# A change to a kernel

A Trainium2 kernel in Tile for eight cores. Each change is traced through the code before it is run; then its result is given, and at the end why.

## The inputs

From the reference program:

~~~python
kernel_name = 'mk_seq_postln_d1_jaxref_r4_fb3145'
~~~

The reference program's inputs, by name, type and shape, before any split over the cores:

~~~text
L0_attn_hidden_states: bfloat16 [8, 2048, 256]
L0_attn_in_proj_w: bfloat16 [1024, 256]
L0_attn_conv1d_w: bfloat16 [512, 4]
L0_attn_conv1d_b: bfloat16 [512]
L0_attn_x_proj_w: bfloat16 [48, 512]
L0_attn_dt_proj_w: bfloat16 [512, 16]
L0_attn_dt_proj_b: bfloat16 [512]
L0_attn_A_log: bfloat16 [512, 16]
L0_attn_D_param: bfloat16 [512]
L0_attn_out_proj_w: bfloat16 [256, 512]
L0_ffn_gate_w: bfloat16 [8, 256]
L0_ffn_ln_w: bfloat16 [256]
L0_ffn_ln_b: bfloat16 [256]
L0_ffn_fc1s: bfloat16 [8, 1024, 256]
L0_ffn_b1s: bfloat16 [8, 1024]
L0_ffn_fc2s: bfloat16 [8, 256, 1024]
L0_ffn_b2s: bfloat16 [8, 256]
~~~

## The kernel

This version passes the check below.

~~~python
from concourse import mybir
import concourse.bass as bass
from concourse.libnrt import PhysicalAddress, get_dma_mask_from_physical, logical_to_physical_core_id
from concourse.masks import make_identity
from concourse.kernels.custom_comms.mesh import tile_mesh_allgather_device, tile_mesh_alltoall_device
F32 = mybir.dt.float32
BF = mybir.dt.bfloat16
I32 = mybir.dt.int32
AF = mybir.ActivationFunctionType
OP = mybir.AluOpType
AX = mybir.AxisListType
ET = mybir.EngineType
PSUM = bass.MemoryType.PSUM
DRAM = bass.MemoryType.DRAM
L, DM, DI, NS = 2048, 256, 512, 16
T = 1024
NCH = T // 128
NE, FF, CAP = 8, 1024, 32
KTOP = 2048.0
EPS = 1e-5
NTH = 7
BASE, SIZE = (0, 12), (12, 4)
GROUPS = [list(range(8))]
def input_shard_spec():
    return {"L0_attn_hidden_states": (("core_a", "core_b", "hbm"), None, None)}
def kernel(tc, ins, outs):
    nc = tc.nc
    I = {k[3:]: v for k, v in ins.items()}
    hid = I["attn_hidden_states"][0]
    with tc.tile_pool(name="const", bufs=1) as cp, tc.tile_pool(name="dram", bufs=1, space=DRAM) as dp:
        ident = cp.tile([128, 128], BF, name="ident")
        make_identity(nc, ident[:])
        xr = cp.tile([128, 16, 264], F32, name="xr")
        yb = cp.tile([128, 16, 256], BF, name="yb")
        st = cp.tile([128, 16, 2], F32, name="st")
        qv = cp.tile([128, 16, 8], F32, name="qv")
        sc = cp.tile([128, 16, 8], F32, name="sc")
        se = cp.tile([128, 8, 16], F32, name="se")
        gsb = cp.tile([128, 8], F32, name="gsb")
        ones = cp.tile([128, 128], BF, name="ones")
        nc.vector.memset(ones[:], 1.0)
        mhalf = cp.tile([128, NCH], F32, name="mhalf")
        nc.gpsimd.memset(mhalf[:], -0.5)
        def rsqrt(out, v):
            n = out.shape[1]
            nc.gpsimd.tensor_scalar(out, v, EPS, None, OP.add)
            nc.gpsimd.tensor_tensor(out, out, mhalf[:, 0:n].unsqueeze(2), OP.pow)
        iot = cp.tile([128, CAP, 8], BF, name="iot")
        nc.gpsimd.iota(iot[:], [[1, CAP], [0, 8]], base=0, channel_multiplier=0, allow_small_or_imprecise_dtypes=True)
        tri = cp.tile([128, 128], BF, name="tri")
        nc.gpsimd.affine_select(tri[:], ones[:], pattern=[[1, 128]], compare_op=OP.is_gt, fill=0.0, base=0, channel_multiplier=-1)
        onef = cp.tile([128, 128], F32, name="onef")
        nc.gpsimd.memset(onef[:], 1.0)
        jt, j78, kt, th0, dt8 = (cp.tile([128, NTH], F32, name=k) for k in ("jt", "j78", "kt", "th0", "dt8"))
        for j in range(NTH):
            nc.gpsimd.memset(jt[:, j:j + 1], j + 1.0)
            nc.gpsimd.memset(j78[:, j:j + 1], (j + 1.0) * 7.0 / 8.0)
            nc.gpsimd.memset(kt[:, j:j + 1], 16384.0 - (KTOP if j < 4 else 2 * KTOP))
            nc.gpsimd.memset(th0[:, j:j + 1], 8.0 ** -(j + 1))
            nc.gpsimd.memset(dt8[:, j:j + 1], 8.0 ** -(j + 1) - (8.0 ** -(j + 2) if j < NTH - 1 else 0.0))
        fc1d = dp.tile([8, 128, 2, 1024], BF, name="fc1d")
        fc2d = dp.tile([8, 128, 8, 256], BF, name="fc2d")
        def ln1(h):
            sl = slice(h * NCH, (h + 1) * NCH)
            m, v = st[:, sl, 0:1], st[:, sl, 1:2]
            q, w1, q2, nb, q22, nb2 = (qv[:, sl, i:i + 1] for i in range(6))
            V = nc.vector
            B3 = [128, NCH, 8]
            lt = sc[:, sl, :]
            V.tensor_tensor(lt, gsb[:].unsqueeze(1).broadcast_to(B3), m.broadcast_to(B3), OP.mult)
            V.tensor_tensor(lt, xr[:, sl, 256:264], lt, OP.subtract)
            V.tensor_tensor(lt, lt, q.broadcast_to(B3), OP.mult)
            V.tensor_reduce(w1, lt, AX.X, OP.max)
            V.tensor_tensor(lt, lt, w1.broadcast_to(B3), OP.subtract)
            nc.scalar.activation(lt, lt, AF.Exp)
            if h == 0:
                yield
            V.tensor_reduce(w1, lt, AX.X, OP.add)
            V.reciprocal(w1, w1)
            if h == 0:
                yield
            V.tensor_tensor(se[:, :, sl].rearrange("p e c -> p c e"), lt, w1.broadcast_to(B3), OP.mult)
            nc.scalar.copy(lt, se[:, :, sl].rearrange("p e c -> p c e"))
            yield
            V.tensor_tensor(w1, q, q, OP.mult)
            V.tensor_tensor(w1, w1, v, OP.mult)
            rsqrt(w1, w1)
            yield
            yield
            yield
            V.tensor_tensor(q2, q, w1, OP.mult)
            V.scalar_tensor_tensor(nb, m, -1.0, q2, OP.mult, OP.mult)
            V.tensor_scalar(q22, q, 2.0, None, OP.mult)
            V.scalar_tensor_tensor(nb2, m, -1.0, q22, OP.mult, OP.mult)
            yield
            for c in range(h * NCH, (h + 1) * NCH):
                nc.scalar.activation(yb[:, c, :], xr[:, c, 0:256], AF.Identity, bias=qv[:, c, 3:4], scale=qv[:, c, 2:3])
                nc.scalar.activation(xr[:, c, 0:256], xr[:, c, 0:256], AF.Identity, bias=qv[:, c, 5:6], scale=qv[:, c, 4:5])
                yield
        with tc.tile_pool(name="mw", bufs=1) as mw, \
             tc.tile_pool(name="mm", bufs=2) as mm, \
             tc.tile_pool(name="mps", bufs=2, space=PSUM) as ps, \
             tc.tile_pool(name="yps", bufs=1, space=PSUM) as yps:
            winT = mw.tile([128, 2, 1024], BF, name="winT")
            nc.sync.dma_start_transpose(out=winT[:, :, 0:512], in_=I["attn_in_proj_w"][0:512, :])
            hTs = []
            for h in range(2):
                hT = mm.tile([128, 2, T], BF, name="hT")
                hTs.append(hT)
            nc.sync.dma_start_transpose(out=hTs[0][:], in_=hid[0:T, :])
            nc.sync.dma_start_transpose(out=winT[:, :, 512:1024], in_=I["attn_in_proj_w"][512:1024, :])
            xpT = mw.tile([128, 4, 48], BF, name="xpT")
            nc.sync.dma_start_transpose(out=xpT[:], in_=I["attn_x_proj_w"][:, :])
            wo = mw.tile([128, 4, 272], BF, name="wo")
            nc.sync.dma_start_transpose(out=wo[:, :, 0:256], in_=I["attn_out_proj_w"][:, :])
            nc.sync.dma_start_transpose(out=hTs[1][:], in_=hid[T:2 * T, :])
            cwb = mw.tile([128, 4, 4], BF, name="cwb")
            nc.scalar.dma_start(out=cwb[:], in_=I["attn_conv1d_w"].rearrange("(t p) k -> p t k", p=128))
            vb = mw.tile([128, 3, 4], BF, name="vb")
            with nc.allow_non_contiguous_dma(reason="small vectors"):
                for i, k in enumerate(("attn_conv1d_b", "attn_dt_proj_b", "attn_D_param")):
                    nc.scalar.dma_start(out=vb[:, i, :], in_=I[k].rearrange("(t p) -> p t", p=128))
            dtwn = mw.tile([128, 4, 16], BF, name="dtwn")
            nc.scalar.dma_start(out=dtwn[:], in_=I["attn_dt_proj_w"].rearrange("(t p) k -> p t k", p=128))
            alb = mw.tile([128, 4, 16], BF, name="alb")
            nc.scalar.dma_start(out=alb[:], in_=I["attn_A_log"].rearrange("(t p) k -> p t k", p=128))
            gwn = mw.tile([8, 256], BF, name="gwn")
            nc.scalar.dma_start(out=gwn[:], in_=I["ffn_gate_w"][:, :])
            won = mm.tile([128, 2, 1024], BF, name="wst", bufs=1)[:, :, 0:512]
            nc.scalar.dma_start(out=won, in_=I["attn_out_proj_w"].rearrange("(k p) d -> p k d", p=128))
            cwf = mw.tile([128, 4, 4], F32, name="cwf")
            nc.vector.tensor_copy(cwf[:], cwb[:])
            dgw = mw.tile([128, 4, 4, 128], BF, name="dgw")
            for d in range(1, 4):
                for k in range(4):
                    nc.vector.tensor_scalar(dgw[:, d, k, :], ident[:], cwf[:, d, k:k + 1], None, OP.mult)
            vf = mw.tile([128, 3, 4], F32, name="vf")
            nc.vector.tensor_copy(vf[:], vb[:])
            negA = mw.tile([128, 4, 16], F32, name="negA")
            nc.scalar.activation(negA[:], alb[:], AF.Exp)
            nc.vector.tensor_scalar(negA[:], negA[:], -1.0, None, OP.mult)
            dgD = mw.tile([128, 4, 128], BF, name="dgD")
            dtwT = mw.tile([16, 512], BF, name="dtwT")
            gT = mw.tile([128, 2, 8], BF, name="gT")
            xcar = mw.tile([128, 4, 3], BF, name="xcar")
            hcar = mw.tile([128, 64], F32, name="hcar")
            crow = [dp.tile([16, T], BF, name=f"crow{h}") for h in range(2)]
            def warm_up():
                warm = ps.tile([128, 512], F32, name="warm", tag="misc")
                for i in range(40):
                    nc.tensor.matmul(warm[:, 0:128], ident[:], ident[:], start=True, stop=True)
            def setup_small():
                tp = ps.tile([128, 512], BF, name="tp", tag="misc")
                for d in range(4):
                    nc.tensor.transpose(tp[0:16, d * 128:(d + 1) * 128], dtwn[:, d, :], ident[:])
                nc.vector.tensor_copy(dtwT[:], tp[0:16, 0:512])
            def setup_gate():
                for k in range(4):
                    nc.gpsimd.tensor_scalar(dgw[:, 0, k, :], ident[:], cwf[:, 0, k:k + 1], None, OP.mult)
                for d in range(4):
                    nc.gpsimd.tensor_scalar(dgD[:, d, :], ident[:], vf[:, 2, d:d + 1], None, OP.mult)
                tp = ps.tile([128, 512], BF, name="tp", tag="misc")
                for k in range(2):
                    nc.tensor.transpose(tp[:, k * 8:(k + 1) * 8], gwn[:, k * 128:(k + 1) * 128], ident[0:8, 0:8])
                nc.vector.tensor_copy(gT[:], tp[:, 0:16].rearrange("p (k e) -> p k e", k=2))
                tg = ps.tile([128, 512], F32, name="tg", tag="misc")
                for d in range(4):
                    for k in range(2):
                        nc.tensor.matmul(tg[:, d * 8:(d + 1) * 8], won[:, k, d * 128:(d + 1) * 128], gT[:, k, :], start=(k == 0), stop=(k == 1))
                for k in range(2):
                    nc.tensor.matmul(tg[:, 32:40], ones[:], gT[:, k, :], start=(k == 0), stop=(k == 1))
                nc.vector.tensor_copy(wo[:, :, 256:264], tg[:, 0:32].rearrange("p (k e) -> p k e", k=4))
                nc.vector.tensor_copy(gsb[:], tg[:, 32:40])
            S = {}
            def proj(wide, fill, evac):
                if wide:
                    p = ps.tile([128, T], F32, name="bu")
                    for nb in range(2):
                        fill(p[:, nb * 512:(nb + 1) * 512], nb)
                    evac(p[:], slice(0, T))
                else:
                    for nb in range(2):
                        p = ps.tile([128, 512], F32, name="p", tag="misc")
                        fill(p[:], nb)
                        evac(p[:], slice(nb * 512, (nb + 1) * 512))
                        if nb == 0:
                            yield 0
            def prologue(h):
                hT = hTs[h]
                direct = h == 0
                A = nc.scalar
                xpre = mm.tile([128, 4, T + 4], BF, name="xpre", bufs=1)
                if h == 0:
                    nc.vector.memset(xpre[:, :, 0:3], 0.0)
                else:
                    A.copy(xpre[:, :, 0:3], xcar[:])
                for et in range(4):
                    def fill(p, nb):
                        for k in range(2):
                            nc.tensor.matmul(p, winT[:, k, et * 128:(et + 1) * 128], hT[:, k, nb * 512:(nb + 1) * 512], start=(k == 0), stop=(k == 1))
                    def evac(p, sl):
                        A.copy(xpre[:, et, 3 + sl.start:3 + sl.stop], p)
                    yield from proj(direct, fill, evac)
                    if not direct:
                        yield 0
                if h == 0:
                    nc.vector.tensor_copy(xcar[:], xpre[:, :, T:T + 3])
                us, szs, deltas, xdts, dgB = [], [], [], [], []
                def do_conv(d):
                    u = mm.tile([128, T], BF, name="u", bufs=7)
                    us.append(u)
                    def fill(p, nb):
                        for k in range(4):
                            nc.tensor.matmul(p, dgw[:, d, k, :], xpre[:, d, k + nb * 512:k + nb * 512 + 512], start=(k == 0), stop=(k == 3))
                    def evac(p, sl):
                        A.activation(u[:, sl], p, AF.Silu if direct else AF.Identity, bias=vf[:, 0, d:d + 1])
                    yield from proj(direct, fill, evac)
                def conv_by_taps(d):
                    u = mm.tile([128, T], BF, name="u", bufs=7)
                    us.append(u)
                    acc = mm.tile([128, T], F32, name="dA", bufs=4)
                    nc.vector.tensor_scalar(acc[:], xpre[:, d, 0:T], cwf[:, d, 0:1], vf[:, 0, d:d + 1], OP.mult, OP.add)
                    for k in range(1, 4):
                        nc.vector.scalar_tensor_tensor(acc[:], xpre[:, d, k:k + T], cwf[:, d, k:k + 1], acc[:], OP.mult, OP.add)
                    return u, acc
                def do_z(d):
                    sz = mm.tile([128, T], BF, name="sz", bufs=6)
                    szs.append(sz)
                    def fill(p, nb):
                        for k in range(2):
                            nc.tensor.matmul(p, winT[:, k, 512 + d * 128:512 + (d + 1) * 128], hT[:, k, nb * 512:(nb + 1) * 512], start=(k == 0), stop=(k == 1))
                    def evac(p, sl):
                        A.copy(sz[:, sl], p)
                    yield from proj(False, fill, evac)
                def silus(ts):
                    for t in ts:
                        A.activation(t[:], t[:], AF.Silu)
                if direct:
                    setup_small()
                    u, acc = conv_by_taps(0)
                    for d in range(1, 4):
                        yield from do_conv(d)
                        if d == 1:
                            A.activation(u[:], acc[:], AF.Silu)
                else:
                    for d in range(3):
                        yield from do_conv(d)
                        yield (0, 0, 42)[d]
                    silus(us[0:2])
                    yield 0
                    yield from do_conv(3)
                    yield 46
                    silus(us[2:4])
                    yield 47
                xd = mm.tile([48, T], BF, name="xd", bufs=1)
                def fill(p, nb):
                    for d in range(4):
                        nc.tensor.matmul(p[0:48, :], xpT[:, d, :], us[d][:, nb * 512:(nb + 1) * 512], start=(d == 0), stop=(d == 3))
                def evac(p, sl):
                    if h == 0:
                        for nb in range(2):
                            nc.vector.tensor_copy(xd[:, nb * 512:(nb + 1) * 512], p[0:48, nb * 512:(nb + 1) * 512])
                    else:
                        A.copy(xd[:, sl], p[0:48, :])
                yield from proj(direct, fill, evac)
                if not direct:
                    yield 0
                nc.sync.dma_start(out=crow[h][:], in_=xd[32:48, :])
                bt = mm.tile([128, NCH, 16, 2], BF, name="bt", bufs=2)
                p = ps.tile([128, 512], F32, name="p", tag="misc")
                for c in range(NCH):
                    for d in range(4):
                        nc.tensor.matmul(p[:, c * 16:(c + 1) * 16], us[d][:, c * 128:(c + 1) * 128], xpT[:, d, 16:32], start=(d == 0), stop=(d == 3))
                A.copy(bt[:], p[:, 0:NCH * 16].rearrange("p (c n) -> p c n", n=16).unsqueeze(3).broadcast_to([128, NCH, 16, 2]))
                if not direct:
                    yield 0
                def do_dt(d, now=False):
                    dl = mm.tile([128, T], F32, name="dl", bufs=6)
                    deltas.append(dl)
                    def fill(p, nb):
                        nc.tensor.matmul(p, dtwT[:, d * 128:(d + 1) * 128], xd[0:16, nb * 512:(nb + 1) * 512], start=True, stop=True)
                    def evac(p, sl):
                        A.activation(dl[:, sl], p, AF.Softplus if now else AF.Identity, bias=vf[:, 1, d:d + 1])
                    yield from proj(now, fill, evac)
                def first_xdt():
                    xdt = mm.tile([128, T], BF, name="xdt")
                    nc.vector.tensor_tensor(xdt[:], deltas[0][:], us[0][:], OP.mult)
                    xt = mm.tile([128, NCH, 128], BF, name="xt", bufs=6)
                    tp = ps.tile([128, NCH, 128], BF, name="tp", tag="misc")
                    for c in range(NCH):
                        nc.tensor.transpose(tp[:, c, :], xdt[:, c * 128:(c + 1) * 128], ident[:])
                    nc.vector.tensor_copy(xt[:], tp[:])
                    xdts.append(xt)
                part = {}
                def do_xdt(d, q):
                    if q == 0:
                        part[d] = mm.tile([128, T], BF, name="xdt")
                    sl = slice(q * T // 4, (q + 1) * T // 4)
                    nc.gpsimd.tensor_tensor(part[d][:, sl], deltas[d][:, sl], us[d][:, sl], OP.mult)
                    if q == 3:
                        xt = mm.tile([128, NCH, 128], BF, name="xt", bufs=6)
                        nc.sync.dma_start_transpose(out=xt[:], in_=part.pop(d)[:])
                        xdts.append(xt)
                def do_dgB(n):
                    t = mm.tile([128, NCH, 128], BF, name="dgB", bufs=17)
                    D4 = [128, NCH, 64, 2]
                    nc.vector.tensor_tensor(t[:].rearrange("p c (t i) -> p c t i", i=2), ident[:].rearrange("p (t i) -> p t i", i=2).unsqueeze(1).broadcast_to(D4), bt[:, :, n, :].unsqueeze(2).broadcast_to(D4), OP.mult)
                    dgB.append(t)
                S[h] = (us, szs, deltas, xdts, dgB, do_dgB, do_xdt)
                def plus(ds):
                    for d in ds:
                        A.activation(deltas[d][:], deltas[d][:], AF.Softplus)
                if direct:
                    yield from do_dt(0, True)
                    do_dgB(0)
                    first_xdt()
                    do_dgB(1)
                    yield 1
                    yield from do_dt(1)
                    yield 0
                    setup_gate()
                    yield 0
                    plus([1])
                    yield 6
                    yield from do_z(0)
                    yield 0
                    yield from do_z(1)
                    yield 11
                    silus(szs[0:2])
                    yield 13
                    yield from do_dt(2)
                    yield 0
                    yield from do_dt(3)
                    yield 17
                    plus([2, 3])
                    yield 20
                    yield from do_z(2)
                    yield 0
                    yield from do_z(3)
                    yield 25
                    silus(szs[2:4])
                else:
                    yield from do_dt(0)
                    yield 0
                    yield from do_dt(1)
                    yield 55
                    plus([0, 1])
                    yield 57
                    yield from do_z(0)
                    yield 0
                    yield from do_z(1)
                    yield 62
                    silus(szs[0:2])
                    yield 64
                    yield from do_dt(2)
                    yield 0
                    yield from do_dt(3)
                    yield 78
                    plus([2, 3])
                    yield 82
                    yield from do_z(2)
                    yield 0
                    yield from do_z(3)
                    yield 88
                    silus(szs[2:4])
            def outproj(h, c, ozs, p):
                hT = hTs[h]
                sl = slice(c * 128, (c + 1) * 128)
                for k in range(2):
                    nc.tensor.matmul(p[:, k * 128:(k + 1) * 128], hT[:, k, sl], ident[:], start=(k == 0), stop=False)
                for k in range(2):
                    nc.tensor.matmul(p[:, 256:264], hT[:, k, sl], gT[:, k, :], start=False, stop=False)
                for d in range(4):
                    nc.tensor.matmul(p[:, 0:264], ozs[d][:, sl], wo[:, d, 0:264], start=False, stop=(d == 3))
            def outproj0():
                junk = mm.tile([128, 256], BF, name="junk", bufs=1)
                for c in range(NCH):
                    p = ps.tile([128, 512], F32, name="p", tag="misc")
                    outproj(0, c, OZ[0], p)
                    nc.scalar.activation(xr[:, c, 0:256], p[:, 0:256], AF.Identity, accum_out=st[:, c, 0:1])
                    nc.scalar.copy(xr[:, c, 256:264], p[:, 256:264])
                    yield
                yield
                sl = slice(0, NCH)
                nc.vector.tensor_scalar(qv[:, sl, 6:7], st[:, sl, 0:1], -1.0 / 256, None, OP.mult)
                nc.vector.tensor_scalar(st[:, sl, 0:1], st[:, sl, 0:1], 1.0 / 256, None, OP.mult)
                for c in range(NCH):
                    nc.scalar.activation(junk[:], xr[:, c, 0:256], AF.Square, bias=qv[:, c, 6:7], accum_out=st[:, c, 1:2])
                    yield
                yield
                nc.vector.tensor_scalar(st[:, sl, 1:2], st[:, sl, 1:2], 1.0 / 256, None, OP.mult)
                rsqrt(qv[:, sl, 0:1], st[:, sl, 1:2])
                yield
                yield
            def outproj1():
                for c in range(NCH):
                    if c % 2 == 1:
                        p = ps.tile([128, T], F32, name="bu")
                    else:
                        p = ps.tile([128, 512], F32, name="p", tag="misc")
                    outproj(1, c, OZ[1], p)
                    cg = NCH + c
                    nc.scalar.copy(xr[:, cg, :], p[:, 0:264])
                    b6 = mm.tile([128, 6], F32, name="b6")
                    nc.vector.bn_stats(b6[:], p[:, 0:256])
                    nc.vector.bn_aggr(st[:, cg, :], b6[:])
                    if c % 2 == 1:
                        rsqrt(qv[:, cg - 1:cg + 1, 0:1], st[:, cg - 1:cg + 1, 1:2])
            def stage_weights():
                for e in range(8):
                    s1 = mm.tile([128, 2, 1024], BF, name="wst", bufs=1)
                    nc.sync.dma_start_transpose(out=s1[:], in_=I["ffn_fc1s"][e])
                    yield
                    nc.sync.dma_start(out=fc1d[e], in_=s1[:])
                    yield
                    s2 = mm.tile([128, 8, 256], BF, name="wst", bufs=1)
                    nc.sync.dma_start_transpose(out=s2[:], in_=I["ffn_fc2s"][e])
                    yield
                    nc.sync.dma_start(out=fc2d[e], in_=s2[:])
                    yield
            OZ = [[], []]
            gated = []
            live = {}
            def feed(i):
                h, d, n = i // 64, i // 16 % 4, i % 16
                us, szs, deltas, xdts, dgB, do_dgB, _ = S[h]
                cb = mm.tile([128, T], BF, name="cb", bufs=3)
                nc.sync.dma_start(out=cb[:], in_=crow[h][n:n + 1, :].partition_broadcast(128))
                dA = mm.tile([128, T], F32, name="dA", bufs=4)
                nc.scalar.activation(dA[:], deltas[d][:], AF.Exp, scale=negA[:, d, n:n + 1])
                live[i] = [cb, dA]
            def fill(i):
                h, d, n = i // 64, i // 16 % 4, i % 16
                xdts, dgB = S[h][3], S[h][4]
                bu = ps.tile([128, T], F32, name="bu")
                for c in range(NCH):
                    nc.tensor.matmul(bu[:, c * 128:(c + 1) * 128], xdts[d][:, c, :], dgB[n][:, c, :], start=True, stop=True)
                live[i].append(bu)
            def scan(i):
                h, j = i // 64, i % 64
                cb, dA, bu = live[i]
                hh = mm.tile([128, T], BF, name="hh", bufs=3)
                nc.vector.tensor_tensor_scan(hh[:], dA[:], bu[:], 0.0 if h == 0 else hcar[:, j:j + 1], OP.mult, OP.add)
                if h == 0:
                    nc.gpsimd.tensor_copy(hcar[:, j:j + 1], hh[:, T - 1:T])
                gg = mm.tile([128, T], BF, name="gg", bufs=3)
                (nc.vector if i == 127 else nc.gpsimd).tensor_tensor(gg[:], hh[:], cb[:], OP.mult)
                live[i] = gg
            def gather_y(i):
                h, d, n = i // 64, i // 16 % 4, i % 16
                us, szs = S[h][0], S[h][1]
                if n == 0:
                    live["y"] = yps.tile([128, T], F32, name="y")
                y, gg = live["y"], live.pop(i)
                for nb in range(2):
                    nc.tensor.matmul(y[:, nb * 512:(nb + 1) * 512], ident[:], gg[:, nb * 512:(nb + 1) * 512], start=(n == 0), stop=(n == 15))
                if n == 10:
                    for nb in range(2):
                        nc.tensor.matmul(y[:, nb * 512:(nb + 1) * 512], dgD[:, d, :], us[d][:, nb * 512:(nb + 1) * 512], start=False, stop=False)
                if n == 15:
                    oz = mm.tile([128, T], BF, name="oz", bufs=4)
                    if i == 127:
                        for sl in (slice(0, 512), slice(512, T)):
                            nc.vector.tensor_tensor(oz[:, sl], szs[d][:, sl], y[:, sl], OP.mult)
                        OZ[h].append(oz)
                    else:
                        nc.scalar.copy(oz[:], y[:])
                        gated.append((h, d, oz))
            def step(g):
                if g is not None:
                    next(g, None)
            def tail0():
                yield from outproj0()
                yield from ln1(0)
            XDT = {(0, 1): 5, (0, 2): 19, (0, 3): 27, (1, 0): 56, (1, 1): 62, (1, 2): 82, (1, 3): 90}
            with tc.manual_schedule(engines={ET.Activation, ET.PE, ET.DVE, ET.Pool, ET.SP}):
                pro0, pro1, wts, t0 = prologue(0), prologue(1), stage_weights(), tail0()
                warm_up()
                hold0 = next(pro0)
                feed(0)
                feed(1)
                fill(0)
                hold = 27
                for i in range(130):
                    if i + 2 < 16:
                        S[0][5](i + 2)
                    if 51 <= i < 67:
                        S[1][5](i - 51)
                    if i + 2 < 128:
                        feed(i + 2)
                    if i + 1 < 128:
                        fill(i + 1)
                    if i < 128:
                        scan(i)
                    if gated:
                        gh, gd, oz = gated.pop()
                        nc.vector.tensor_tensor(oz[:], oz[:], S[gh][1][gd][:], OP.mult)
                        OZ[gh].append(oz)
                    if i >= 2:
                        gather_y(i - 2)
                    for (xh, xd), i0 in XDT.items():
                        if i0 <= i < i0 + 4:
                            S[xh][6](xd, i - i0)
                    if hold0 <= i:
                        hold0 = next(pro0, 999)
                    if hold <= i:
                        hold = next(pro1, 999)
                    if i >= 68:
                        step(t0)
                    if i % 4 == 3:
                        step(wts)
                for _ in t0:
                    pass
                for _ in wts:
                    pass
                outproj1()
        with tc.tile_pool(name="ew", bufs=1) as ew, \
             tc.tile_pool(name="em", bufs=2) as em, \
             tc.tile_pool(name="eps", bufs=1, space=PSUM) as ps:
            fc1 = [ew.tile([128, 2, 1024], BF, name=f"fc1_{e}") for e in range(8)]
            fc2 = [ew.tile([128, 8, 256], BF, name=f"fc2_{e}") for e in range(8)]
            loads = [(t[e], dr[e]) for e in range(8) for t, dr in ((fc1, fc1d), (fc2, fc2d))]
            for t, dr in loads[:2]:
                nc.sync.dma_start(out=t[:], in_=dr)
            l1 = ln1(1)
            next(l1)
            al = ew.tile([128, 8, 16], F32, name="al")
            tile_mesh_alltoall_device(tc, al[:], se[:], replica_groups=GROUPS)
            og = [ew.tile([128, 8, 1024], BF, name=f"og{i}") for i in range(2)]
            lwb = ew.tile([128, 2, 2], BF, name="lwb")
            with nc.allow_non_contiguous_dma(reason="small vectors"):
                nc.sync.dma_start(out=lwb[:, 0, :], in_=I["ffn_ln_w"].rearrange("(t p) -> p t", p=128))
                nc.sync.dma_start(out=lwb[:, 1, :], in_=I["ffn_ln_b"].rearrange("(t p) -> p t", p=128))
            lw = ew.tile([128, 2, 2], F32, name="lw")
            nc.gpsimd.tensor_copy(lw[:], lwb[:])
            b1n = ew.tile([64, 128], BF, name="b1n")
            nc.sync.dma_start(out=b1n[:], in_=I["ffn_b1s"].rearrange("e (k p) -> (e k) p", p=128))
            b1 = ew.tile([128, 64], F32, name="b1")
            tpb = ps.tile([128, 512], BF, name="tpb", tag="pz", bufs=3)
            nc.tensor.transpose(tpb[:, 0:64], b1n[:], ident[0:64, 0:64])
            nc.scalar.copy(b1[:], tpb[:, 0:64])
            b2 = ew.tile([128, 8, 256], BF, name="b2")
            scb = ew.tile([128, 16, 8], BF, name="scb")
            nc.gpsimd.tensor_copy(scb[:], sc[:])
            mark = dp.tile([2, 16], F32, name="mark")
            hold_loads = tc.manual_schedule(engines={ET.SP})
            hold_loads.__enter__()
            nc.sync.dma_start(out=mark[0:1, :], in_=al[0:1, 0, :])
            nc.sync.dma_start(out=b2[:], in_=I["ffn_b2s"].rearrange("e d -> (e d)").unsqueeze(0).partition_broadcast(128))
            for t, dr in loads[2:13]:
                nc.sync.dma_start(out=t[:], in_=dr)
            alf = al[:].rearrange("p r c -> p (r c)")
            lo = ew.tile([128, 1], F32, name="lo")
            wd = ew.tile([128, 1], F32, name="wd")
            gs = ew.tile([128, 1], F32, name="gs")
            base = ew.tile([128, NTH], F32, name="base")
            jks = [ew.tile([128, 128], BF, name=f"jk{j}") for j in range(NTH + 1)]
            ge = ew.tile([128, NTH], F32, name="ge")
            th = th0
            act_order = tc.manual_schedule(engines={ET.Activation})
            act_order.__enter__()
            for it in range(8):
                cn = em.tile([128, NTH], F32, name="cn")
                for j in range(4, NTH):
                    nc.scalar.activation(jks[j][:], alf, AF.Sign, bias=th[:, j:j + 1], scale=-1.0, accum_out=cn[:, j:j + 1])
                for j in range(4):
                    nc.vector.tensor_scalar(jks[j][:], alf, th[:, j:j + 1], 0.0, OP.is_lt, OP.add, accum_out=cn[:, j:j + 1])
                if it == 1:
                    nc.vector.tensor_scalar(wd[:], lo[:], 7.0 / 8.0, None, OP.mult)
                elif it > 1:
                    nc.vector.scalar_tensor_tensor(lo[:], gs[:], wd[:, 0:1], lo[:], OP.mult, OP.add)
                    nc.vector.tensor_scalar(wd[:], wd[:], 1.0 / 8.0, None, OP.mult)
                if 1 <= it < 7:
                    nc.vector.tensor_scalar(gs[:], wd[:], 1.0 / 8.0, None, OP.mult)
                    nc.vector.tensor_scalar(base[:], jt[:], gs[:, 0:1], lo[:, 0:1], OP.mult, OP.add)
                pc = ps.tile([128, NTH], F32, name="pc", tag="py", bufs=2)
                nc.tensor.matmul(pc[:], onef[:], cn[:], start=True, stop=True)
                if it == 0:
                    nc.vector.scalar_tensor_tensor(ge[:], pc[:], 1.0, kt[:], OP.mult, OP.is_le)
                    nc.vector.scalar_tensor_tensor(jks[NTH][:, 0:NTH], ge[:], 1.0, dt8[:], OP.mult, OP.mult, accum_out=lo[:])
                    th = em.tile([128, NTH], F32, name="th")
                    nc.vector.tensor_scalar(th[:], j78[:], lo[:, 0:1], lo[:, 0:1], OP.mult, OP.add)
                else:
                    nc.vector.scalar_tensor_tensor(ge[:], pc[:], 1.0, kt[:], OP.mult, OP.is_le, accum_out=gs[:])
                    if it < 7:
                        th = em.tile([128, NTH], F32, name="th")
                        nc.vector.scalar_tensor_tensor(th[:], wd[:].broadcast_to([128, NTH]), gs[:, 0:1], base[:], OP.mult, OP.add)
                    else:
                        nc.vector.scalar_tensor_tensor(lo[:], gs[:], wd[:, 0:1], lo[:], OP.mult, OP.add)
                if it == 0:
                    for _ in range(4):
                        next(l1)
                else:
                    next(l1, None)
            tha = ew.tile([128, 8, 1], F32, name="tha")
            tile_mesh_allgather_device(tc, tha[:], lo[:], "R p f -> S p R f", replica_groups=GROUPS)
            for _ in l1:
                pass
            act_order.__exit__(None, None, None)
            hold_loads.__exit__(None, None, None)
            mk = ew.tile([128, 16, 8], BF, name="mk")
            nc.vector.tensor_tensor(mk[:], sc[:], tha[:].rearrange("p e o -> p o e").broadcast_to([128, 16, 8]), OP.is_ge)
            pp = ps.tile([128, 256], F32, name="pp", tag="pz", bufs=3)
            mkf = mk[:].rearrange("p c e -> p (c e)")
            nc.tensor.matmul(pp[:, 0:128], tri[:], mkf, start=True, stop=True)
            nc.tensor.matmul(pp[:, 128:256], ones[:], mkf, start=True, stop=True)
            mxc = ew.tile([128, 1], F32, name="mxc")
            nc.vector.tensor_reduce(mxc[:], pp[:, 128:256], AX.X, OP.max)
            mxi = ew.tile([128, 1], I32, name="mxi")
            nc.vector.tensor_copy(mxi[:], mxc[:])
            warm = ps.tile([128, 512], F32, name="warm", tag="pf", bufs=3)
            for i in range(14):
                nc.tensor.matmul(warm[:, 0:128], ident[:], mkf, start=True, stop=True)
            pos = ew.tile([128, 16, 8], F32, name="pos")
            nc.vector.tensor_scalar(pos[:], mk[:], -1000.0, 1000.0, OP.mult, OP.add)
            nc.vector.tensor_tensor(pos[:], pos[:], pp[:, 0:128].rearrange("p (c e) -> p c e", e=8), OP.add)
            gl = ew.tile([128, 1], F32, name="gl")
            rz = ew.tile([128, 1], F32, name="rz")
            nc.gpsimd.tensor_copy(rz[:], mxc[:])
            s2 = ew.tile([128, 16, 2], F32, name="s2")
            rs = ew.tile([128, 16, 2], F32, name="rs")
            ohw = ew.tile([128, 2, 16, CAP, 8], BF, name="ohw")
            oh, wh = ohw[:, 0], ohw[:, 1]
            og = [t[:] for t in og] + [ohw[:].rearrange("p a c j e -> p (a c j e)").rearrange("p (r f) -> p r f", r=8)]
            def tables(out, slot):
                S4 = [128, 4, CAP, 8]
                pb = em.tile([128, 4, 8], BF, name="pb")
                nc.vector.tensor_copy(pb[:], slot)
                nc.vector.tensor_tensor(out, pb[:].unsqueeze(2).broadcast_to(S4), iot[:].unsqueeze(1).broadcast_to(S4), OP.is_equal)
            def weigh(out, hot, score):
                S4 = [128, 4, CAP, 8]
                nc.vector.tensor_tensor(out, hot, score.unsqueeze(2).broadcast_to(S4), OP.mult)
            def gather(rows, hot, xt, act, c2s):
                for c2 in c2s:
                    for k in range(2):
                        p = ps.tile([128, 2, CAP, 8], F32, name="pg", tag="pf" if act and k == 1 else "pz", bufs=3)
                        for cc in range(2):
                            c = c2 * 2 + cc
                            nc.tensor.matmul(p[:, cc].rearrange("p j e -> p (j e)"), rows[:, c, k * 128:(k + 1) * 128], hot[:, c].rearrange("p j e -> p (j e)"), start=True, stop=True)
                        o = xt[:, k, :, c2 * 2:c2 * 2 + 2, :].rearrange("p e c j -> p c j e")
                        if act and k == 1:
                            nc.scalar.activation(o, p[:], AF.Identity, bias=lw[:, 1, k:k + 1], scale=lw[:, 0, k:k + 1])
                        else:
                            nc.vector.tensor_scalar(o, p[:], lw[:, 0, k:k + 1], lw[:, 1, k:k + 1], OP.mult, OP.add)
            def flip(hot, wT):
                p = ps.tile([128, 8, 128], BF, name="pw", tag="pz", bufs=3)
                for e in range(8):
                    nc.tensor.transpose(p[:, e, :], hot[:, :, :, e].rearrange("p c j -> p (c j)"), ident[:])
                nc.vector.tensor_copy(wT, p[:])
            def up(e, xt, hx, f0, nf):
                n = hx.shape[2]
                p = ps.tile([128, 512], F32, name="pf", tag="pf", bufs=3)
                for f in range(f0, f0 + nf):
                    for k in range(2):
                        nc.tensor.matmul(p[:, (f - f0) * n:(f - f0 + 1) * n], fc1[e][:, k, f * 128:(f + 1) * 128], xt[:, k, e].rearrange("p c j -> p (c j)"), start=(k == 0), stop=(k == 1))
                for f in range(f0, f0 + nf):
                    nc.scalar.activation(hx[:, f, :], p[:, (f - f0) * n:(f - f0 + 1) * n], AF.Gelu_apprx_tanh, bias=b1[:, e * 8 + f:e * 8 + f + 1])
            def down(e, hx, ys):
                for s in range(ys.shape[1]):
                    p = ps.tile([128, 512], F32, name="py", tag="py", bufs=2)
                    for f in range(8):
                        nc.tensor.matmul(p[:, 0:256], hx[:, f, s * 128:(s + 1) * 128], fc2[e][:, f, :], start=(f == 0), stop=(f == 7))
                        if f % 4 == 3:
                            yield
                    nc.vector.tensor_tensor(ys[:, s, e, :], p[:, 0:256], b2[:, e, :], OP.add)
            def combine(c0, wT, ys, pair):
                pz = [ps.tile([128, 512], F32, name="pz", tag="pz", bufs=3) for _ in range(2)]
                for e in range(8):
                    for cc in (pair, pair + 1):
                        r = slice(cc * 32, (cc + 1) * 32)
                        nc.tensor.matmul(pz[cc - pair][:, 0:256], wT[r, e, :], ys[r, e, :], start=(e == 0), stop=(e == 7), tile_position=(cc * 32, 0))
                for cc in (pair, pair + 1):
                    row = xr[:, bass.ds(c0 + cc, 1), 0:256]
                    nc.vector.tensor_tensor(row, row, pz[cc - pair][:, 0:256].unsqueeze(1), OP.add)
            xts = [ew.tile([128, 2, 8, SIZE[g], CAP], BF, name=f"xt{g}") for g in range(2)]
            wTs = [ew.tile([128, SIZE[g] // 4, 8, 128], BF, name=f"wT{g}") for g in range(2)]
            yss = [ew.tile([128, SIZE[g] // 4, 8, 256], BF, name=f"ys{g}") for g in range(2)]
            def experts():
                with tc.manual_schedule(engines={ET.PE, ET.Activation, ET.DVE}):
                    nc.scalar.activation(gl[:], rz[:], AF.Gelu_apprx_tanh)
                    for c0 in (0, 4, 8):
                        tables(oh[:, c0:c0 + 4], pos[:, c0:c0 + 4, :])
                    gather(yb[:, 0:12], oh[:, 0:12], xts[0], True, range(6))
                    tables(oh[:, 12:16], pos[:, 12:16, :])
                    for c0 in (0, 4, 8, 12):
                        weigh(wh[:, c0:c0 + 4], oh[:, c0:c0 + 4], scb[:, c0:c0 + 4])
                    for t in og[0:2]:
                        tf = t.bitcast(F32).rearrange("p r f -> p (r f)")
                        nc.gpsimd.tensor_scalar(tf, rz[:].broadcast_to([128, 4096]), 0.0, None, OP.mult)
                    hxs = {}
                    for u in range(17):
                        dn = None
                        if u > 0:
                            pg, pe = divmod(u - 1, 8)
                            dn = down(pe, hxs[u - 1], yss[pg])
                        if u < 16:
                            g, e = divmod(u, 8)
                            hxs[u] = em.tile([128, 8, SIZE[g] * CAP], BF, name="hx")
                            nf = (1, 4)[g]
                            for f in range(0, 8, nf):
                                up(e, xts[g], hxs[u], f, nf)
                                if dn is not None:
                                    next(dn, None)
                        if dn is not None:
                            for _ in dn:
                                pass
                        if 1 <= u <= 2:
                            gather(yb[:, 12:16], oh[:, 12:16], xts[1], False, [u - 1])
                        elif 4 <= u <= 6:
                            flip(wh[:, (u - 4) * 4:(u - 3) * 4], wTs[0][:, u - 4])
                        elif u == 7:
                            flip(wh[:, 12:16], wTs[1][:, 0])
                        elif 8 <= u <= 14:
                            if u == 8:
                                ctx = slots(6)
                                cc = ctx.__enter__()
                            i = u - 8
                            if i < 6:
                                combine(i // 2 * 4, wTs[0][:, i // 2], yss[0][:, i // 2], i % 2 * 2)
                            if i > 0:
                                j = i - 1
                                finish(j * 2, og[j // 2][:, :, j % 2 * 512:(j % 2 + 1) * 512], cc, cc.sems[j], True)
                            if i < 6:
                                moments(i * 2)
                            else:
                                ctx.__exit__(None, None, None)
                                ctx = slots(2)
                                cc = ctx.__enter__()
                    for i in range(2):
                        combine(12, wTs[1][:, 0], yss[1][:, 0], i * 2)
                        moments(12 + i * 2)
                        finish(12 + i * 2, og[0][:, :, i * 512:(i + 1) * 512], cc, cc.sems[i], False)
                    ctx.__exit__(None, None, None)
            def spill(c0):
                rows, hot, whot = (yss[0][:, i].rearrange("p e d -> p (e d)")[:, 0:1024] for i in range(3))
                rows = rows.rearrange("p (c d) -> p c d", d=256)
                hot, whot = (t.rearrange("p (c j e) -> p c j e", c=4, j=CAP) for t in (hot, whot))
                nc.vector.tensor_copy(rows, yb[:, bass.ds(c0, 4), :])
                tables(hot, pos2[:, bass.ds(c0, 4), :])
                weigh(whot, hot, scb[:, bass.ds(c0, 4), :])
                gather(rows, hot, xts[1], False, range(2))
                flip(whot, wTs[1][:, 0])
                for e in range(8):
                    hx = em.tile([128, 8, 4 * CAP], BF, name="hx")
                    for f in (0, 4):
                        up(e, xts[1], hx, f, 4)
                    for _ in down(e, hx, yss[1]):
                        pass
                for pair in (0, 2):
                    combine(c0, wTs[1][:, 0], yss[1][:, 0], pair)
            def to_first(cc, recv, dst, src):
                for arm in tc.SwitchCoreId([ET.Pool], n=128):
                    r = arm.logical % 8
                    first = logical_to_physical_core_id(arm.logical - r)
                    pa = PhysicalAddress.from_phys(first)
                    cc.remote_dma(dst[:, r, :], src, remote_sem=recv, pid=pa.pnc, routing_id=pa.rid,
                                  dma_engine_mask=get_dma_mask_from_physical(arm.pa.phys, first))
                    if r == 0:
                        n = sum(bin(get_dma_mask_from_physical(logical_to_physical_core_id(arm.logical + q), first)).count("1") for q in range(8))
                        cc.wait_inc(recv, n, acquire=[dst])
            def slots(k):
                return tc.collective(replica_groups=GROUPS, shared_outs=og if k == 6 else og[0:1], sems=k, stream="out", alternate_barrier_sems=True)
            def moments(c0):
                for c in (c0, c0 + 1):
                    b6 = em.tile([128, 6], F32, name="b6")
                    nc.vector.bn_stats(b6[:], xr[:, c, 0:256])
                    nc.vector.bn_aggr(s2[:, c, :], b6[:])
                rsqrt(rs[:, c0:c0 + 2, 0:1], s2[:, c0:c0 + 2, 1:2])
            def finish(c0, dst, cc, recv, early):
                r2, n2 = rs[:, c0:c0 + 2, 0:1], rs[:, c0:c0 + 2, 1:2]
                nc.vector.scalar_tensor_tensor(n2, s2[:, c0:c0 + 2, 0:1], -1.0, r2, OP.mult, OP.mult)
                ob = em.tile([128, 2, 256], BF, name="ob", bufs=3)
                nc.vector.tensor_scalar(ob[:, 0, :], xr[:, c0, 0:256], r2[:, 0], n2[:, 0], OP.mult, OP.add)
                if early:
                    nc.gpsimd.tensor_scalar(ob[:, 1, :], xr[:, c0 + 1, 0:256], r2[:, 1], n2[:, 1], OP.mult, OP.add)
                else:
                    nc.scalar.activation(ob[:, 1, :], xr[:, c0 + 1, 0:256], AF.Identity, bias=n2[:, 1], scale=r2[:, 1])
                to_first(cc, recv, dst, ob[:].rearrange("p c d -> p (c d)"))
                for r in range(8):
                    nc.sync.dma_start(out=outs[0][r, c0 * 128:(c0 + 2) * 128, :].rearrange("(c p) d -> p c d", p=128), in_=dst[:, r, :].rearrange("p (c d) -> p c d", d=256))
            pos2 = ew.tile([128, 16, 8], F32, name="pos2")
            tc.mark_branch_hint_location("spill", "LikelyTaken")
            over = nc.values_load(mxi[0:1, 0:1], min_val=0, max_val=128)
            with tc.If(over > CAP, label="spill"):
                for t, dr in loads[13:]:
                    nc.sync.dma_start(out=t[:], in_=dr)
                nc.vector.tensor_copy(pos2[:], pos[:])
                with tc.For_i(0, 128 // CAP - 1):
                    nc.vector.tensor_scalar(pos2[:], pos2[:], -float(CAP), None, OP.add)
                    with tc.For_i(0, 16, 4) as c0:
                        spill(c0)
            for t, dr in loads[13:]:
                nc.sync.dma_start(out=t[:], in_=dr)
            experts()
~~~

## The check

Each version is built for the chip and then run in the instruction-level simulator with its race detector on. The run must end, and the outputs must be finite and agree with the reference within bounds. A version can fail by a data race, a semaphore race, a deadlock, NaN or inf, wrong values, a read of memory that it has not written, or a refusal by the build. The simulator fills memory that was never written with NaN and refuses most reads of bytes that still belong to an earlier tile. Tile gives a tile its slot at its first write; tiles of one tag take their slots in the order in which the code first writes them, while other ready work may be reordered; a deadlock over slots is found when the kernel is built.

## Change 1, to the kernel above

~~~diff
--- before.py
+++ after.py
@@ -128,6 +128,8 @@
             nc.scalar.dma_start(out=gwn[:], in_=I["ffn_gate_w"][:, :])
             won = mm.tile([128, 2, 1024], BF, name="wst", bufs=1)[:, :, 0:512]
             nc.scalar.dma_start(out=won, in_=I["attn_out_proj_w"].rearrange("(k p) d -> p k d", p=128))
+            id64 = mw.tile([128, 64], BF, name="id64")
+            nc.vector.tensor_tensor(id64[:], ident[:, 0:64], ident[:, 64:128], OP.add)
             cwf = mw.tile([128, 4, 4], F32, name="cwf")
             nc.vector.tensor_copy(cwf[:], cwb[:])
             dgw = mw.tile([128, 4, 4, 128], BF, name="dgw")
@@ -302,9 +304,9 @@
                         nc.sync.dma_start_transpose(out=xt[:], in_=part.pop(d)[:])
                         xdts.append(xt)
                 def do_dgB(n):
-                    t = mm.tile([128, NCH, 128], BF, name="dgB", bufs=17)
-                    D4 = [128, NCH, 64, 2]
-                    nc.vector.tensor_tensor(t[:].rearrange("p c (t i) -> p c t i", i=2), ident[:].rearrange("p (t i) -> p t i", i=2).unsqueeze(1).broadcast_to(D4), bt[:, :, n, :].unsqueeze(2).broadcast_to(D4), OP.mult)
+                    t = mm.tile([128, NCH, 64], BF, name="dgB", bufs=17)
+                    D4 = [128, NCH, 32, 2]
+                    nc.vector.tensor_tensor(t[:].rearrange("p c (t i) -> p c t i", i=2), id64[:].rearrange("p (t i) -> p t i", i=2).unsqueeze(1).broadcast_to(D4), bt[:, :, n, :].unsqueeze(2).broadcast_to(D4), OP.mult)
                     dgB.append(t)
                 S[h] = (us, szs, deltas, xdts, dgB, do_dgB, do_xdt)
                 def plus(ds):
@@ -434,7 +436,8 @@
                 xdts, dgB = S[h][3], S[h][4]
                 bu = ps.tile([128, T], F32, name="bu")
                 for c in range(NCH):
-                    nc.tensor.matmul(bu[:, c * 128:(c + 1) * 128], xdts[d][:, c, :], dgB[n][:, c, :], start=True, stop=True)
+                    for r in (0, 64):
+                        nc.tensor.matmul(bu[:, c * 128 + r:c * 128 + r + 64], xdts[d][r:r + 64, c, :], dgB[n][r:r + 64, c, :], start=True, stop=True, tile_position=(r, 0))
                 live[i].append(bu)
             def scan(i):
                 h, j = i // 64, i % 64
~~~

### Trace

1. Hunks, in order.
 - Hunk 1 adds `id64`, a [128, 64] BF tile in pool `mw` (bufs=1, 128 bytes per partition), written once by a VectorE add of the two column halves of `ident`.
 - Hunk 2 shrinks tag `dgB` (17 slots) from [128, 8, 128] to [128, 8, 64] BF, and multiplies `id64` instead of `ident` by `bt`, with `D4` = [128, 8, 32, 2].
 - Hunk 3 touches `fill`: each 128-row matmul into `bu` becomes two 64-row matmuls with `tile_position=(r, 0)`, r = 0 and 64. `bu` is [128, 1024] F32, 4096 bytes per partition, two PSUM banks.

2. Hunk 1: who writes `id64`, and before which read? `make_identity(nc, ident[:])` writes `ident` earlier; the add reads columns 0:64 and 64:128. The first reader is `do_dgB(0)`, run from `next(pro0)` well after the add in program order, and Tile tracks that read after write. Both inputs start at partition 0, so they share a quadrant. The content is 1 at (p, q) where p = q or p = q + 64, and 0 elsewhere. No sum exceeds 1, so BF holds it exactly.

3. Space. The new tile adds 128 bytes per partition. Each `dgB` slot falls from 2048 to 1024 bytes, so 17 slots free 17408 bytes. SBUF use falls.

4. Hunk 2 shapes. `t` viewed `(t i)` with i=2 is [128, 8, 32, 2]. `id64` viewed the same way is [128, 32, 2], and `unsqueeze(1)` broadcasts it over 8. `bt[:, :, n, :]` is [128, 8, 2], and `unsqueeze(2)` broadcasts it over 32. All agree with `D4`. The result is `dgB[n][p, c, q]` = bt[p, c, n] where q = p mod 64, else 0. `S[h]` carries the same list, and `fill` is its only reader, so no reader still expects 128 columns.

5. Hunk 3 arithmetic. The old product was bu[m, c*128 + p] = xt[p, c, m] * bt[p, c, n].
 - For r = 0, the contraction over partitions 0..63 gives column c*128 + q from p = q.
 - For r = 64, partitions 64..127 give column c*128 + 64 + q from p = 64 + q.
 - The same 1024 columns are covered, each once. At c = 0 they are 0:64 and 64:128, at c = 4 they are 512:576 and 576:640, and at c = 7 they are 896:960 and 960:1024.
 No output crosses the bank edge at column 512. Were the matmuls to run one after the other, the values would be right.

6. Accumulation flags. Every matmul has `start=True, stop=True`. The second one's start clears `has_written` bits for the whole bank, but not data. Nothing accumulates onto `bu` afterwards, so the cleared bits do no harm.

7. Operand legality. Stationary `xdts[d][r:r + 64, c, :]` and moving `dgB[n][r:r + 64, c, :]` both start at partition 0 or 64, matching the row of `tile_position`. The output starts at partition 0, matching column 0. M is 128 and N is 64. Nothing here is outside the stated rules.

8. May the two row tiles write `bu` at once? For i = 0, c = 0, the first matmul uses array rows 0..63 and writes columns 0:64 on all 128 partitions, bank 0 of `bu`. The next instruction on the engine uses rows 64..127 and writes columns 64:128 of the same bank and all four quadrants. The row groups are disjoint, and the Trainium skill's TensorE page says such tiles run concurrently, starting about 4 ns apart. Its PSUM page says different row tiles cannot access one bank at the same time, that software must synchronise them, and that such writes raise `PSUM_COLLISION` at four or more fp32 columns per matmul. Here there are 64.

9. Does anything separate them? Both are TensorE instructions writing disjoint columns of one tile, and Tile leaves two TensorE instructions to queue order alone. Tile's bank tracking does not cover different row tiles writing one bank. `manual_schedule` fixes issue order only, and queue order does not keep concurrent tiles apart. No wait stands between them. The pattern repeats for all eight c (four pairs in each bank) and for all 128 calls of `fill`, the first being `fill(0)` before the loop.

10. Comparison with the other user of row tiles, `combine`: `pz[cc - pair]` gives rows cc*32 and (cc+1)*32 separate PSUM tiles, hence separate banks. The new `fill` has no such separation, since r = 0 and r = 64 share one `bu` bank.

11. Remaining places. `live[i].append(bu)` and the scan's read of `bu` on VectorE are unchanged, and Tile orders that read after the TensorE writes. The number of `bu` tiles is unchanged, so no slot cycle is added.

12. Weighing. Shapes, values, space and initialisation hold. The unordered pair of row-tile writes into one bank is met at `fill(0)`, c = 0, on every schedule. The forecast is a PSUM bank conflict between the r = 0 and r = 64 matmuls, reported as a race.

Verdict before the run: it fails with a data race (chance of passing: 5 in 100).

### Result

The version failed with a data race.

~~~text
concourse.bass_interp.WorkerRaceCondition: Worker process crashed during simulation: 1 (exit code 1), 2 (exit code 1), 3 (exit code 1), 4 (exit code 1), 5 (exit code 1), 6 (exit code 1), 7 (exit code 1), 8 (exit code 1)
Worker 1 raised bass_rust.PsumBankConflict: PSUM bank conflict (core 0): PE WRITE(bu_423) and the earlier PE WRITE(bu_423) both use PSUM bank 4, partitions 0-31, and nothing orders them: the earlier instruction is PE instruction #270 and engine PE is only synchronized with PE instructions through #268. PSUM collision: two Tensor Engine matmuls from different row tiles (stationary operands at SBUF partitions 0 and 64, tiling mode 64x128) write the same PSUM bank quadrant (partitions 0-127 and 0-127) without ordering. The PE array runs different row tiles of one tiling mode concurrently; on trn2 [cut]
Prior Instruction I-424 :  PE Matmult out=[dt.float32@bu_423_set:[[1024, 128], [1, 64]]] in=[dt.bfloat16@dgB_398_set:[[512, 64], [1, 64]], dt.bfloat16@xt_402_set:[[1024, 64], [1, 128]]] start_tensor_calc=True stop_tensor_calc=True tile_size=(64, 128) tile_position=(0, 0) ldweights=False  layer=timed_kernel
Current Instruction I-425 :  PE Matmult out=[dt.float32@bu_423_set+64:[[1024, 128], [1, 64]]] in=[dt.bfloat16@dgB_398_set+32768:[[512, 64], [1, 64]], dt.bfloat16@xt_402_set+65536:[[1024, 64], [1, 128]]] start_tensor_calc=True stop_tensor_calc=True tile_size=(64, 128) tile_position=(64, 0) ldweights=False  layer=timed_kernel
Prior Instruction Traceback:
File "kernel.py", line 485, in kernel
fill(0)
File "kernel.py", line 440, in fill
nc.tensor.matmul(bu[:, c * 128 + r:c * 128 + r + 64], xdts[d][r:r + 64, c, :], dgB[n][r:r + 64, c, :], start=True, stop=True, tile_position=(r, 0))
~~~

## Trying a fix

Steps 8 and 9 found this fault. I-424 (row 0, PE #270) writes `bu_423` columns 0:64, I-425 (row 64) columns 64:128, both in PSUM bank 4, and PE is synchronized only through #268. Each row tile needs its own bank, with time t at row t // 8, chunk t % 8.

~~~diff
--- before.py
+++ after.py
@@ -273,5 +273,5 @@
                 for c in range(NCH):
                     for d in range(4):
-                        nc.tensor.matmul(p[:, c * 16:(c + 1) * 16], us[d][:, c * 128:(c + 1) * 128], xpT[:, d, 16:32], start=(d == 0), stop=(d == 3))
+                        nc.tensor.matmul(p[:, c * 16:(c + 1) * 16], us[d][:].rearrange("p (t c) -> p c t", c=NCH)[:, c, :], xpT[:, d, 16:32], start=(d == 0), stop=(d == 3))
                 A.copy(bt[:], p[:, 0:NCH * 16].rearrange("p (c n) -> p c n", n=16).unsqueeze(3).broadcast_to([128, NCH, 16, 2]))
                 if not direct:
@@ -287,5 +287,5 @@
                 def first_xdt():
                     xdt = mm.tile([128, T], BF, name="xdt")
-                    nc.vector.tensor_tensor(xdt[:], deltas[0][:], us[0][:], OP.mult)
+                    nc.vector.tensor_tensor(xdt[:].rearrange("p (c t) -> p c t", c=NCH), deltas[0][:].rearrange("p (t c) -> p c t", c=NCH), us[0][:].rearrange("p (t c) -> p c t", c=NCH), OP.mult)
                     xt = mm.tile([128, NCH, 128], BF, name="xt", bufs=6)
                     tp = ps.tile([128, NCH, 128], BF, name="tp", tag="misc")
@@ -299,5 +299,5 @@
                         part[d] = mm.tile([128, T], BF, name="xdt")
                     sl = slice(q * T // 4, (q + 1) * T // 4)
-                    nc.gpsimd.tensor_tensor(part[d][:, sl], deltas[d][:, sl], us[d][:, sl], OP.mult)
+                    nc.gpsimd.tensor_tensor(part[d][:].rearrange("p (c t) -> p c t", c=NCH)[:, :, q * 32:(q + 1) * 32], deltas[d][:, sl].rearrange("p (t c) -> p c t", c=NCH), us[d][:, sl].rearrange("p (t c) -> p c t", c=NCH), OP.mult)
                     if q == 3:
                         xt = mm.tile([128, NCH, 128], BF, name="xt", bufs=6)
@@ -438,5 +438,5 @@
                 for c in range(NCH):
                     for r in (0, 64):
-                        nc.tensor.matmul(bu[:, c * 128 + r:c * 128 + r + 64], xdts[d][r:r + 64, c, :], dgB[n][r:r + 64, c, :], start=True, stop=True, tile_position=(r, 0))
+                        nc.tensor.matmul(bu[:].rearrange("p (t c) -> p c t", c=NCH)[:, c, r:r + 64], xdts[d][r:r + 64, c, :], dgB[n][r:r + 64, c, :], start=True, stop=True, tile_position=(r, 0))
                 live[i].append(bu)
             def scan(i):
~~~

Row p of chunk c now stands for time 8p + c in `xt` and `bt` alike. Row tile 0 therefore writes only `bu` columns below 512, and row tile 64 only those from 512 up, which are separate banks. The scan still reads natural time order. No tile grows. The risks are the stepped PSUM output, the stepped stationary operand and the reordered product writes; `flip` already passes a stepped operand, so the patch should pass. Chance of passing: 85 in 100.

The patched version passed the check.

The run confirms that the patched version passes; it was not run on a chip. The patch cures the fault and keeps `id64`, the 64-column `dgB` and both row tiles, with no order added. It gives up unit-step output into `bu`, unit-step reads of `deltas` and `us` in the products for `xdt`, and the unit-step stationary operand `us[d]` of the `bt` matmuls. The innermost runs written to `xdt` keep unit step. No run tested a hunk alone. The text before the patch says "Each row tile needs its own bank"; that is stricter than the rule, since a wait between successive writes of different row tiles into one bank would also be sound. No other printed place needs mending.

## Why change 1 failed

The deciding rule is in the message, and the Trainium skill's PSUM page states it too: different row tiles must not write one bank at the same time, and software must order them. Before the change, one matmul per c covered all 128 rows, so `fill` had no second row tile to order.

A run on a chip would be affected too (not run here): the PSUM page reports error 1004 at four or more fp32 columns per matmul from different row tiles, and each here writes 64.

The trace in hindsight. The forecast was right, by the real cause. Steps 8 and 9 decided it, and both hold; `fill(0)` at c = 0 is the place that the message names. Recounted: 17 × 1024 = 17408 bytes freed, eight pairs per `fill`, four per bank, 128 calls of `fill`, all as stated. Step 5's result for ordered matmuls was not run: the simulation stopped at the first pair, and the patched version maps time to rows and columns differently. Step 10's contrast with `combine` holds in the code: its row tiles go to separate `pz` tiles of one full bank each.

To carry over. When a matmul is split over the contraction rows with `tile_position`, check that row tiles with no wait between them do not write the same 32-partition quadrant of one PSUM bank; separate banks are the simple way. Disjoint columns of that quadrant and issue order on TensorE do not separate them.
